# A change to a kernel

A Trainium2 kernel in raw Bass. Each change is traced through the code before it is run; then its result is given, and at the end why.

## The inputs

From the reference program:

~~~python
kernel_name = 'mk_adaln_d1_jaxref_r8_41a9a2'
_drawn_inputs = setup_inputs
def setup_inputs(seed: int=0):
    np.random.seed(seed)
    _w = jnp.asarray
    def _L0_attn_setup():
        import jax, jax.numpy as jnp
        import numpy as np
        NUM_HEADS = 16
        key = jax.random.key(seed)
        k1, k2, k3 = jax.random.split(key, 3)
        B, S, H = (2, 256, 256)
        x = jax.random.normal(k1, (B, S, H), dtype=jnp.float32)
        lim_qkv = (6.0 / (H + 3 * H)) ** 0.5
        lim_out = (6.0 / (H + H)) ** 0.5
        Wqkv = jax.random.uniform(k2, (3 * H, H), jnp.float32, -lim_qkv, lim_qkv)
        bqkv = jnp.zeros((3 * H,), jnp.float32)
        Wout = jax.random.uniform(k3, (H, H), jnp.float32, -lim_out, lim_out)
        bout = jnp.zeros((H,), jnp.float32)
        return {'x': x, 'Wqkv': Wqkv, 'bqkv': bqkv, 'Wout': Wout, 'bout': bout}
    _L0_attn_in = _L0_attn_setup()
    def _L0_ffn_setup():
        import jax, jax.numpy as jnp
        import numpy as np
        E, H, I = (8, 256, 512)
        TOP_K = 1
        B, S = (1, 256)
        key = jax.random.key(seed)
        ks = jax.random.split(key, 7)
        std = 0.02
        return {'hidden_states': jax.random.normal(ks[0], (B, S, H), dtype=jnp.float32), 'router_w': jax.random.normal(ks[1], (E, H), dtype=jnp.float32) * std, 'gate_up_proj': jax.random.normal(ks[2], (E, H, 2 * I), dtype=jnp.float32) * std, 'down_proj': jax.random.normal(ks[3], (E, I, H), dtype=jnp.float32) * std, 'shared_gate_w': jax.random.normal(ks[4], (H, I), dtype=jnp.float32) * std, 'shared_up_w': jax.random.normal(ks[5], (H, I), dtype=jnp.float32) * std, 'shared_down_w': jax.random.normal(ks[6], (I, H), dtype=jnp.float32) * std}
    _L0_ffn_in = _L0_ffn_setup()
    _L0_c = _w((lambda *s: np.random.randn(*s).astype(np.float32) * 0.05)(4, 256))
    _L0_wmod = _w((lambda *s: np.random.randn(*s).astype(np.float32) * 0.05)(256, 6 * 256) * 256 ** (-0.5))
    _d = {'L0_attn_x': _L0_attn_in['x'], 'L0_attn_Wqkv': _L0_attn_in['Wqkv'], 'L0_attn_bqkv': _L0_attn_in['bqkv'], 'L0_attn_Wout': _L0_attn_in['Wout'], 'L0_attn_bout': _L0_attn_in['bout'], 'L0_ffn_router_w': _L0_ffn_in['router_w'], 'L0_ffn_gate_up_proj': _L0_ffn_in['gate_up_proj'], 'L0_ffn_down_proj': _L0_ffn_in['down_proj'], 'L0_ffn_shared_gate_w': _L0_ffn_in['shared_gate_w'], 'L0_ffn_shared_up_w': _L0_ffn_in['shared_up_w'], 'L0_ffn_shared_down_w': _L0_ffn_in['shared_down_w'], 'L0_c': _L0_c, 'L0_wmod': _L0_wmod}
    _x0 = _d['L0_attn_x']
    _d['L0_attn_x'] = jax.random.normal(jax.random.fold_in(jax.random.key(seed), 1), (4, 512, 256), dtype=_x0.dtype)
    del _x0
    return _d
def setup_inputs(seed=0):
    import zlib
    import numpy as np
    out = dict(_drawn_inputs(seed))
    spreads = {'L0_attn_bqkv': (0.0, 0.309), 'L0_attn_bout': (0.0, 0.332)}
    factors = {'L0_ffn_router_w': 8.0,
     'L0_ffn_gate_up_proj': 8.0,
     'L0_ffn_down_proj': 8.0,
     'L0_ffn_shared_gate_w': 8.0,
     'L0_ffn_shared_up_w': 8.0,
     'L0_ffn_shared_down_w': 8.0}
    for name, (base, spread) in spreads.items():
        noise = np.random.default_rng([zlib.crc32(name.encode()), seed]).standard_normal(out[name].shape)
        drawn = base * np.exp(spread * noise) if base else spread * noise
        out[name] = jnp.asarray(drawn.astype(out[name].dtype))
    for name, factor in factors.items():
        out[name] = (out[name] * factor).astype(out[name].dtype)
    return out
~~~

## The kernel

This version passes the check below. Parts that the changes do not touch are left out, as marked.

~~~python
import numpy as np
import concourse.bass as bass
from concourse import mybir
from contextlib import ExitStack
F32, F16, BF16, I32 = mybir.dt.float32, mybir.dt.float16, mybir.dt.bfloat16, mybir.dt.int32
U32 = mybir.dt.uint32
ALU = mybir.AluOpType
ACT = mybir.ActivationFunctionType
AX = mybir.AxisListType
P = 128
B, S, H = 4, 512, 256
NH, HD = 16, 16
E, I = 8, 512
TT = S // P
NT = B * TT
KC = H // P
FC = I // P
RT = NT + E - 1
WS = 64.0
EPS = 1e-5
WE = KC * 2 * I + FC * H
WX = 2 * WE
ROW = 520
OOB = 1 << 20
NEG = -1e30
UNITS = 11
BU = 4 * UNITS
CUM = [4, 8, 10, 11]
STEP = 1024
GR = 8
YR = 4
NEAR = 3
GAP = 10240
DEEP = 1
POOL_UNITS = (9, 11, 13, 15)
NG = 4
def group_heads(g):
    return g % 2, 4 * (g // 2)
def place(e):
    return (E - e) * WX + (GAP if E - e >= NEAR else 0)
def query_units():
    return [(0, 0, 4), (1, 0, 2), (1, 2, 2)] + [(t, i, 1) for t in (2, 3) for i in range(4)]
def key_units():
    return [(0, i, 1) for i in range(4)] + [(1, i, 1) for i in range(4)] + [(2, 0, 2), (2, 2, 2), (3, 0, 4)]
SIDE = [(1, "max", 0, 1), (4, "v", 1, 0), (5, "stats1", 2, 0), (6, "v", 1, 1),
        (9, "attn", -1, 0), (10, "norm1", 2, 0), (11, "attn", -1, 1),
        (14, "turn", 2, 0), (16, "turn", 2, 1), (19, "out", -1, 0), (21, "out", -1, 1),
        (22, "stats2", -1, 0), (23, "qk", 2, 0), (25, "scale2", -1, 0), (25, "qk", 2, 1), (26, "max", 1, 0),
        (27, "scale2", -1, 1), (28, "parts2", -1, 0), (29, "scale2", -1, 2), (29, "qk", 2, 2),
        (30, "parts2", -1, 1), (31, "scale2", -1, 3), (31, "qk", 2, 3), (33, "parts2", -1, 2),
        (35, "parts2", -1, 3), (7, "bias", 0, 0), (38, "h2", -1, 0), (40, "h2", -1, 1),
        (42, "route", -1, 0)]
LAST = [(3, "up", 0, 0), (7, "hidden", 0, 0), (8, "up", 0, 1), (12, "hidden", 0, 1), (13, "up", 0, 2),
        (17, "hidden", 0, 2), (18, "up", 0, 3), (24, "hidden", 0, 3), (28, "down", 0, 0),
        (31, "down", 0, 1)]
def side_jobs(b, n):
    jobs = [(job, b + d, part) for at, job, d, part in SIDE if at == n and 0 <= b + d < B]
    if b == B - 1:
        jobs += [(job, c, part) for at, job, c, part in LAST if at == n]
    return jobs
def build(nc, x, wqkvT, bqkv, bqkc, woutT, bout, rwT, gup, down, sgw, suw, sdw, cT, wmod, out):
    ctx = ExitStack()
    with ctx:
        def sb(name, shape, dt=F32):
            return ctx.enter_context(nc.sbuf_tensor(name, shape, dt))
        def sem(name):
            return ctx.enter_context(nc.semaphore(name))
        qk_d = nc.dram_tensor("qk_d", [2, 2, NH, 3, HD, S], F16).ap()
        ng_d = nc.dram_tensor("ng_d", [2, 2, 2, 32, P], F16).ap()
        mod_d = nc.dram_tensor("mod_d", [B, 4 * H], F32).ap()
        gb_d = nc.dram_tensor("gb_d", [B, H], F32).ap()
        xs_d = nc.dram_tensor("xs_d", [RT * P, ROW // 2], U32).ap()
        W = sb("W", [P, (E + 1) * WX + GAP], F16)
        x_sb = sb("x_sb", [P, NT, H])
        row = sb("row", [P, NT, ROW], F16)
        row32 = row[:, :, :].bitcast(F32)
        h2T = sb("h2T", [P, 2, KC, B * S], F16)
        stage = sb("stage", [P, 3, STEP])
        ffn = W[:, NEAR * WX:NEAR * WX + GAP].bitcast(F32)
        probs = W[:, (E + 1) * WX:(E + 1) * WX + GAP].bitcast(F32)
        gbb = sb("gbb", [P, B, H])
        boutb = sb("boutb", [P, H])[:, :]
        bga = sb("bga", [P, H])[:, :]
        ident = sb("ident", [P, P])
        ident16 = sb("ident16", [P, P], F16)
        identb = sb("identb", [P, P], BF16)
        maskb = sb("maskb", [P, P], BF16)
        tri16 = sb("tri16", [P, P], F16)
        ones16 = sb("ones16", [P, P], F16)
        neghalf = sb("neghalf", [P, TT])
        iw_i = sb("iw_i", [P, E], I32)
        ij_i = sb("ij_i", [P, NT], I32)
        it_i = sb("it_i", [P, RT], I32)
        iw = sb("iw", [P, E])
        ij = sb("ij", [P, NT])
        it = sb("it", [P, RT])
        cs = sb("cs", [P, 2, KC, B])
        sac = sb("sac", [P, KC, B])
        cac = sb("cac", [P, KC, B])
        bqk = sb("bqk", [P, 4])
        st1 = sb("st1", [P, NT, 6])
        mv1 = sb("mv1", [P, NT, 2])
# ... lines 103 to 134 left out
        fill = fillb[:, :]
        at = [0]
        def early(cols, dt=F32):
            n = cols * (2 if dt == F32 else 1)
            v = W[:, at[0]:at[0] + n]
            at[0] += n
            return v.bitcast(F32) if dt == F32 else v
        wq16 = early(2 * KC * 3 * H, F16).rearrange("p (s k n) -> p s k n", s=2, k=KC)
        xn = early(TT * H).rearrange("p (t n) -> p t n", t=TT)
        h1 = early(2 * KC * S, F16).rearrange("p (s k n) -> p s k n", s=2, k=KC)
        h32 = early(KC * S).rearrange("p (k n) -> p k n", k=KC)
        q32 = h32
        bvb = early(H)
        qk16 = early(4 * 2 * S, F16).rearrange("p (a c n) -> p a c n", a=4, c=2)
        qs, ks, v1 = [], [], []
        for _ in range(2):
            qs.append(early(NH * S, F16).rearrange("p (h two n) -> p h two n", two=2, n=S))
            ks.append(early(NH // 2 * S, F16).rearrange("p (h n) -> p h n", n=S))
            v1.append(early(TT * NH * 17 + 16))
        wo16 = early(2 * KC * H, F16).rearrange("p (s k n) -> p s k n", s=2, k=KC)
        OTs = early(2 * S).rearrange("p (r n) -> p r n", r=2)
        an = early(TT * H).rearrange("p (t n) -> p t n", t=TT)
        aT = early(2 * KC * S, F16).rearrange("p (s k n) -> p s k n", s=2, k=KC)
        bc = early(2 * 3 * H).rearrange("p (r n) -> p r n", r=2)
        o1 = early(TT * H).rearrange("p (t n) -> p t n", t=TT)
        h2f = o1
        assert at[0] <= (E + 1) * WX
        pt_at = [0, 4 * 512, 4 * 896, 4 * 1152]
        PT = [probs[:, pt_at[j]:pt_at[j] + 4 * (S - P * j)].rearrange("p (i n) -> p i n", i=4)
              for j in range(TT)]
        wm = stage[:, :, :].rearrange("p a b -> p (a b)").rearrange("p (k n) -> p k n", k=KC)
        hs = h2T[:, :, :, :].rearrange("p a b c -> p (a b c)").bitcast(F32)
        wq_s = hs[:, 0:KC * 3 * H].rearrange("p (k n) -> p k n", k=KC)
# ... lines 168 to 178 left out
        bank = [ctx.enter_context(nc.psum_tensor(f"bank{i}", [P, 512], F32)) for i in range(8)]
        S0, S1, T0, T1, T2, OTb, M0, M1 = bank
        SB, TB, MB = [S0, S1], [T0, T1, T2], [M0, M1]
# ... lines 182 to 247 left out
        s_eld = [sem(f"s_eld{r}") for r in range(3)]
        s_eh = sem("s_eh")
        s_el = sem("s_el")
        s_elp = sem("s_elp")
# ... lines 252 to 284 left out
        QU, KU = query_units(), key_units()
        def side_bank(job, c, k):
            tail = {"attn": [T0, T1], "out": [T2, OTb], "h2": [T0, T1], "route": [T2]}
            head = {"turn": [M1, M0], "qk": [M1, M0, S0, S1]}
            if c == 0 and job in head:
                return head[job][k]
            return tail[job][k] if c == B - 1 and job in tail else M1
        def released(job, c, k):
            return {"down": (s_ye, TT * c + 2 * (k + 1)),
                    "max": (s_neg, 2 * c + k + 1), "v": (s_v, TT * c + 2 * (k + 1)),
                    "attn": (s_atl, KC * c + k + 1), "turn": (s_h32, KC * c + k + 1),
                    "out": (s_x2, TT * c + 2 * (k + 1)), "qk": (s_q32, 4 * c + k + 1),
                    "h2": ((s_hta, s_htd)[k % 2], c + 1), "route": (s_lg, c + 1)}[job]
        unit_list = [(E - i, u) for i in (0, 1, 2, 3, 4, 8, 5, 6, 7) for u in range(3)]
        def split_done(n):
            by_pool = n in POOL_UNITS
            return (s_elp if by_pool else s_el,
                    sum((m in POOL_UNITS) == by_pool for m in range(n + 1)))
        def up_banks(n):
            return (S0, S1) if n < FC * DEEP or n % 2 == 0 else (M0, M1)
        NU = len(unit_list)
        def early_splits(b, gr):
            if b == B - 2:
                return range(3 * gr // 2, 3 * (gr + 1) // 2)
            if b == B - 1:
                return range(6, 8) if gr == 0 else range(8, 9) if gr == 1 else range(0)
            return range(0)
        def ffn_splits(n):
            return (2, 1, 1, 1, 1, 1, 2, 2, 2, 2, 2, 1)[n - FC * DEEP]
# ... lines 314 to 317 left out
        def _(sp):
# ... lines 319 to 332 left out
            def qk_out(b, f):
                r = b % 2
                for a, j, part in ((0, 0, 0), (0, 2, 0), (1, 0, 2), (1, 1, 2), (0, 1, 1), (1, 2, 3)):
                    if (a, j) == (0, 0):
                        sp.wait_ge(s_qh, 4 * b + 2 * (f + 1))
                    if (a, j) == (0, 1):
                        sp.wait_ge(s_ql, 4 * b + 2 * (f + 1))
                    sp.dma_start(qk_d[r, a, 8 * f:8 * f + 8, j], qk16[:, part, f]).then_inc(s_qkw[r][f], 16)
            def stacks(b, f):
                r = b % 2
# ... lines 343 to 354 left out
            def mod_rows(b):
                r = b % 2
                if b >= 2:
                    sp.wait_ge(s_rl, TT * (b - 1))
                sp.dma_start(bc[:, r, :], mod_d[b, 0:3 * H].partition_broadcast(P)).then_inc(s_bc[r], 16)
            def maxima_out(b, f):
                sp.wait_ge(s_neg, 2 * b + f + 1)
                sp.dma_start(ng_d[b % 2, f].rearrange("s p q -> p s q"), negm[:, :, :]).then_inc(s_ngw, 16)
            def maxima(b, f):
                r = b % 2
                sp.wait_ge(s_ngw, 16 * (2 * b + f + 1))
                src = ng_d[r, f].rearrange("s (two i t) q -> two s i (t q)", two=2, i=4)
                for par in range(2):
                    sp.dma_start(qs[r][P - 2:P, 4 * f:4 * f + 4, par], src[par]).then_inc(s_ng[r][f], 16)
            def expert_load(n):
                e, u = unit_list[n]
                if n == 0:
                    sp.wait_ge(s_mp, 1)
                if n >= 3:
                    sp.wait_ge(*split_done(n - 3))
                dst = stage[:, n % 3, :]
                s = s_eld[n % 3]
                if e == E:
                    if u < 2:
                        sp.dma_start(dst[:, 0:I], sgw[u * P:(u + 1) * P, :]).then_inc(s, 16)
                        sp.dma_start(dst[:, I:2 * I], suw[u * P:(u + 1) * P, :]).then_inc(s, 16)
                    else:
                        sp.dma_start(dst.rearrange("p (f n) -> p f n", f=FC),
                                     sdw.rearrange("(f p) n -> p f n", p=P)).then_inc(s, 32)
                elif u < 2:
                    sp.dma_start(dst, gu_v[e, u]).then_inc(s, 32)
                else:
                    sp.dma_start(dst.rearrange("p (f n) -> p f n", f=FC), dn_v[e]).then_inc(s, 32)
            qk_out(0, 0)
# ... lines 389 to 419 left out
            def result(b):
                sp.wait_ge(s_x3, TT * (b + 1))
                sp.dma_start(out[b].rearrange("(t p) n -> p t n", p=P),
                             x_sb[:, TT * b:TT * (b + 1), :]).then_inc(s_out, 16)
# ... lines 424 to 443 left out
        def _(po):
            g = nc.gpsimd
            n_po = [0]
            def link(ins):
                n_po[0] += 1
                ins.then_inc(s_po, 1)
                po.wait_ge(s_po, n_po[0])
            link(g.memset(ident[:, :], 0.0))
            link(g.affine_select(out=ident[:, :], in_=ident[:, :], compare_op=ALU.not_equal, fill=1.0,
                                 base=0, pattern=[[-1, P]], channel_multiplier=1))
            g.tensor_copy(ident16[:, :], ident[:, :])
            g.memset(neghalf[:, :], -0.5).then_inc(s_const, 1)
            po.wait_ge(s_const, 1)
            def constants():
                link(g.tensor_copy(identb[:, :], ident[:, :]))
                link(g.memset(maskb[:, :], 0.0))
                g.affine_select(out=maskb[:, :], in_=maskb[:, :], compare_op=ALU.is_ge, fill=NEG,
                                base=0, pattern=[[-1, P]], channel_multiplier=1).then_inc(s_const, 1)
                po.wait_ge(s_const, 2)
                link(g.memset(v1[0], 1.0))
                g.memset(v1[1], 1.0).then_inc(s_const, 1)
                po.wait_ge(s_const, 3)
                link(g.memset(ks[1][32:64], 1.0))
                link(g.memset(ks[1][96:128], 1.0))
                g.memset(qs[1].rearrange("p h two n -> p (h two n)").bitcast(F32), 0.0).then_inc(s_const, 1)
                po.wait_ge(s_const, 4)
                link(g.memset(fill, 0.0))
                g.memset(fill[:, 514:516].bitcast(I32), OOB).then_inc(s_const, 1)
# ... lines 472 to 475 left out
                                base=-1, pattern=[[1, P]], channel_multiplier=-1)
                g.iota(iw_i[:, :], pattern=[[-1, E]], base=E, channel_multiplier=0)
                g.iota(ij_i[:, :], pattern=[[P, NT]], base=0, channel_multiplier=0)
                link(g.iota(it_i[:, :], pattern=[[1, RT]], base=0, channel_multiplier=0))
                g.tensor_copy(iw[:, :], iw_i[:, :])
                g.tensor_copy(ij[:, :], ij_i[:, :])
                g.tensor_copy(it[:, :], it_i[:, :])
                g.iota(row32[:, :, 257].bitcast(I32), pattern=[[P, NT]], base=0, channel_multiplier=1)
                g.iota(row32[:, :, 258].bitcast(I32), pattern=[[1, B], [0, TT]], base=0, channel_multiplier=0)
                link(g.memset(row32[:, :, 259], 0.0))
            def rstd(ve, mv, rs, b, ready, done):
                c = slice(TT * b, TT * (b + 1))
                po.wait_ge(ready, b + 1)
                link(g.tensor_scalar(ve[:, c], mv[:, c, 1], EPS, 0.0, ALU.add, ALU.add))
                g.tensor_tensor(rs[:, c], ve[:, c], neghalf[:, :], ALU.pow).then_inc(done, 1)
            def h_low(b, k):
                po.wait_ge(s_h32, KC * b + k + 1)
                if b and k == 0:
                    po.wait_ge(s_qkv, 6 * b)
                g.tensor_tensor(h1[:, 1, k], h32[:, k], h1[:, 0, k], ALU.subtract).then_inc(s_h1l, 1)
            def qk_low(b, u):
                po.wait_ge(s_q32, 4 * b + u + 1)
                if b and u % 2 == 0:
                    po.wait_ge(s_qkw[(b - 1) % 2][u // 2], 16 * 6 * ((b - 1) // 2 + 1))
                g.tensor_tensor(qk16[:, 2 * (u % 2) + 1, u // 2], q32[:, u % 2],
                                qk16[:, 2 * (u % 2), u // 2], ALU.subtract).then_inc(s_ql, 1)
            def bias_x(b):
                po.wait_ge(s_bc[b % 2], 16 * (b // 2 + 1))
                po.wait_ge(s_xn, TT * (b + 1))
                if b == 0:
                    po.wait_ge(s_bias, 48)
                link(g.tensor_tensor(bga, boutb, bc[:, b % 2, 0:H], ALU.mult))
                for t in range(TT):
                    i = g.tensor_tensor(x_sb[:, TT * b + t], x_sb[:, TT * b + t], bga, ALU.add)
                link(i)
                g.tensor_copy(ve1[0:1, 0:1], ve1[0:1, 0:1]).then_inc(s_xb, 1)
            def mask(G, j):
                po.wait_ge(s_exp, UNITS * G + CUM[j])
                d = PT[j][:, :, 0:P]
                g.affine_select(out=d, in_=d, compare_op=ALU.is_ge, fill=0.0, base=0,
                                pattern=[[0, 4], [1, P]], channel_multiplier=-1).then_inc(s_msk, 1)
            def modulate2(b, t):
                po.wait_ge(s_hm, TT * b + t + 1 - (2 if b == B - 1 else 0))
                link(g.tensor_tensor(h2f[:, t], h2f[:, t], bc[:, b % 2, 2 * H:3 * H], ALU.mult))
                g.tensor_tensor(h2f[:, t], h2f[:, t], bc[:, b % 2, H:2 * H], ALU.add).then_inc(s_h2, 1)
            rstd(ve1, mv1, rs1, 0, s_mv, s_rstd)
            h_low(0, 0)
            h_low(0, 1)
            for u in range(4):
                qk_low(0, u)
            constants()
            for b in range(-1, B):
                for n in range(BU):
                    if b >= 0 and n % UNITS + 1 in CUM:
                        mask(NG * b + n // UNITS, CUM.index(n % UNITS + 1))
                    for job, c, k in side_jobs(b, n):
                        if job == "stats1":
                            rstd(ve1, mv1, rs1, c, s_mv, s_rstd)
                        elif job == "turn":
                            h_low(c, k)
                        elif job == "qk":
                            qk_low(c, k)
                        elif job == "stats2":
                            rstd(ve2, mv2, rs2, c, s_mv2, s_rstd2)
                        elif job == "scale2":
                            modulate2(c, k)
                        elif job == "bias":
                            bias_x(c)
            def split_low(n):
                e, u = unit_list[n]
                c = place(e) + STEP * u
                po.wait_ge(s_eh, n + 1)
                link(g.tensor_scalar(stage[:, n % 3, :], stage[:, n % 3, :], WS, 0.0, ALU.mult, ALU.add))
                g.tensor_tensor(W[:, c + WE:c + WE + STEP], stage[:, n % 3, :], W[:, c:c + STEP],
                                ALU.subtract).then_inc(s_elp, 1)
            split_low(POOL_UNITS[0])
            rstd(ve2, mv2, rs2, B - 1, s_mv2, s_rstd2)
            for t in (2, 3):
                modulate2(B - 1, t)
            for n in POOL_UNITS[1:]:
                split_low(n)
            po.wait_ge(s_pos, 1)
            po.wait_ge(s_srow, 1)
            po.wait_ge(s_fill, 16)
            for n in range(NT):
                g.indirect_dma_start(xs_d, bass.IndirectOffsetOnAxis(ap=pos_i[:, n:n + 1].bitcast(U32), axis=0),
                                     row[:, n, :].bitcast(U32), None).then_inc(s_sct, 16)
            def gate_rows(r):
                po.wait_ge(s_ld[r % NT], 16 * (r // NT + 1))
                if r == 0:
                    po.wait_ge(s_u, FC * B)
                if r >= GR:
                    po.wait_ge(s_rye, r - GR + 1)
                g.indirect_dma_start(gbr[r % GR], None, gb_d,
                                     bass.IndirectOffsetOnAxis(ap=row32[:, r % NT, 258:259].bitcast(U32), axis=0)
                                     ).then_inc(s_gbr[r % GR], 16)
            for r in range(4):
                gate_rows(r)
            po.wait_ge(s_out, 16 * B)
            for r in range(RT):
                po.wait_ge(s_rye, r + 1)
                g.indirect_dma_start(out.rearrange("b s n -> (b s) n"),
                                     bass.IndirectOffsetOnAxis(ap=row32[:, r % NT, 257:258].bitcast(U32), axis=0),
                                     ry[r % YR], None, bounds_check=B * S - 1, oob_is_err=False,
                                     compute_op=ALU.add).then_inc(s_add, 16)
                if r + 4 < RT:
                    gate_rows(r + 4)
                po.wait_ge(s_add, 16 * (r + 1))
        @block.scalar
        def _(ac):
            a = nc.scalar
            ac.wait_ge(s_c, 16)
            a.activation(cs[:, 1], cs[:, 0], ACT.Silu).then_inc(s_sc, 1)
            ac.wait_ge(s_wq, 16)
            a.activation(wq16[:, 0], wq_s, ACT.Copy, scale=WS).then_inc(s_wh, 1)
            def other_high():
                ac.wait_ge(s_wo, 32)
                a.activation(wo16[:, 0], wo_s, ACT.Copy, scale=WS).then_inc(s_wh, 1)
                a.activation(rw16[:, 0], rw_s[:, :, :], ACT.Copy, scale=WS).then_inc(s_wh, 1)
            def h_parts(b, k):
                ac.wait_ge(s_xt, KC * b + k + 1)
                if b == 0 and k == 0:
                    ac.wait_ge(s_col, 1)
                if b and k == 0:
                    ac.wait_ge(s_qkv, 6 * b)
                    ac.wait_ge(s_ql, 4 * b)
                for dst, s in ((h1[:, 0, k], s_h1h), (h32[:, k], s_h32)):
                    a.activation(dst, side_bank("turn", b, k)[:, :], ACT.Identity, bias=sac[:, k, b:b + 1],
                                 scale=cac[:, k, b:b + 1]).then_inc(s, 1)
            def qk_parts(b, u):
# ... lines 606 to 608 left out
                if u >= 2:
                    ac.wait_ge(s_ql, 4 * b + u - 1)
                else:
                    ac.wait_ge(s_h1l, KC * (b + 1))
                isk = u % 2
                for dst, s in ((qk16[:, 2 * isk, u // 2], s_qh), (q32[:, u % 2], s_q32)):
                    a.activation(dst, side_bank("qk", b, u)[:, :], ACT.Identity,
                                 bias=bqk[:, 2 * isk + u // 2:2 * isk + u // 2 + 1],
                                 scale=1.0 / WS if isk else 0.25 / WS).then_inc(s, 1)
            def exps(N):
                G, n = N // UNITS, N % UNITS
                j, i, m = KU[n]
                w = S - P * j
                ac.wait_ge(s_st, N + 1)
                if i == 0 and G:
                    ac.wait_ge(s_pv, 4 * (G - 1) + j + 1)
                a.activation(PT[j][:, i:i + m, :],
                             TB[N % 3][:, 0:m * w].rearrange("p (i n) -> p i n", i=m),
                             ACT.Exp).then_inc(s_exp, 1)
            def outs(G):
                ac.wait_ge(s_pv, 4 * G + 4)
                if G >= 2:
                    ac.wait_ge(s_rt, G - 1)
                a.activation(OTs[:, G % 2], OTb[:, :], ACT.Copy).then_inc(s_ote, 1)
            def attn_high(b, k):
                ac.wait_ge(s_at, KC * b + k + 1)
                if b and k == 0:
                    ac.wait_ge(s_o, TT * b)
                a.activation(aT[:, 0, k], side_bank("attn", b, k)[:, :], ACT.Copy).then_inc(s_ath, 1)
            def rows_high(b, t):
                n = TT * b + t
                if b == B - 1 and t < 2:
                    ac.wait_ge(s_h2v, t + 1)
                elif b == B - 1:
                    ac.wait_ge(s_h2, n - 1)
                else:
                    ac.wait_ge(s_h2, n + 1)
                a.activation(row[:, n, 0:H], h2f[:, t], ACT.Copy).then_inc(s_rh, 1)
            def h2_high(b):
                ac.wait_ge(s_ht, 2 * b + 1)
                a.activation(h2T[:, 0, :, S * b:S * (b + 1)],
                             side_bank("h2", b, 0)[:, :].bitcast(F16).rearrange("p (k n) -> p k n", k=KC),
                             ACT.Copy).then_inc(s_hta, 1)
            def split_high(n):
                e, u = unit_list[n]
                ac.wait_ge(s_eld[n % 3], 32 * (n // 3 + 1))
                if n == 0:
# ... lines 656 to 664 left out
                elif n == 21:
                    ac.wait_ge(s_rl, NT)
                c = place(e) + STEP * u
                a.activation(W[:, c:c + STEP], stage[:, n % 3, :],
                             ACT.Copy, scale=WS).then_inc(s_eh, 1)
            def silu(n):
                ac.wait_ge(s_g, n + 1)
                if n == 0:
                    ac.wait_ge(s_pv, 16 * (B - 1))
                if n >= 2:
                    ac.wait_ge(s_hid, n - 1)
                deep = n < FC * DEEP
                a.activation(g32[:, n % 2], up_banks(n)[0][:, :], ACT.Tanh if deep else ACT.Silu,
                             scale=0.5 / WS if deep else 1.0 / WS).then_inc(s_silu, 1)
            def hidden_high(n):
                ac.wait_ge(s_hid, n + 1)
                if n >= FC and n % FC == 0:
                    ac.wait_ge(s_y, TT * (n // FC))
                a.activation(hT[:, 0, n % FC], hid[:, n % 2], ACT.Copy).then_inc(s_hh, 1)
# ... lines 684 to 688 left out
            for b in range(-1, B):
                for n in range(BU):
                    G = NG * b + n // UNITS
                    if b >= 0:
                        exps(BU * b + n)
                    if n % UNITS == 4 and G > 0:
                        outs(G - 1)
                    for job, c, k in side_jobs(b, n):
# ... lines 697 to 708 left out
                        elif job == "hidden":
                            hidden_high(FC * c + k)
                    if n % UNITS == 8:
                        for u in early_splits(b, n // UNITS):
                            split_high(u)
            outs(NG * B - 1)
# ... lines 715 to 734 left out
            def routed_high(r):
                ac.wait_ge(s_rht, r + 1)
                if r >= 2:
                    ac.wait_ge(s_ry, r - 1)
                a.activation(rhT[:, r % 2, 0].rearrange("p f n -> p (f n)"), T1[:, :],
                             ACT.Copy).then_inc(s_rhh, 1)
# ... lines 741 to 750 left out
        def _(ve):
            v = nc.vector
            n_dv = [0]
            def link(ins):
                n_dv[0] += 1
                ins.then_inc(s_dv, 1)
                ve.wait_ge(s_dv, n_dv[0])
            def stats1(b):
                ve.wait_ge(s_x[b], 16)
                for t in range(TT):
                    i = v.bn_stats(st1[:, TT * b + t], x_sb[:, TT * b + t])
                link(i)
                for t in range(TT):
                    i = v.bn_aggr(mv1[:, TT * b + t], st1[:, TT * b + t])
                i.then_inc(s_mv, 1)
            def norm1(b):
                ve.wait_ge(s_rstd, b + 1)
                ve.wait_ge(s_mv, b + 1)
                if b:
                    ve.wait_ge(s_xt, KC * b)
                for t in range(TT):
                    n = TT * b + t
                    v.tensor_scalar(xn[:, t], x_sb[:, n], mv1[:, n, 0:1], rs1[:, n:n + 1],
                                    ALU.subtract, ALU.mult).then_inc(s_xn, 1)
            def v_out(b, k):
                ve.wait_ge(s_qkv, 6 * b + 5 + k)
                if k == 0 and b == 0:
                    ve.wait_ge(s_const, 3)
                if k == 0 and b >= 2:
                    ve.wait_ge(s_pv, 16 * (b - 1))
                for t in (2 * k, 2 * k + 1):
                    dst = v1[b % 2][:, NH * 17 * t:NH * 17 * (t + 1)].rearrange("p (h d) -> p h d", d=17)
                    src = M1[:, H * (t % 2):H * (t % 2 + 1)].rearrange("p (h d) -> p h d", d=HD)
                    v.scalar_tensor_tensor(dst[:, :, 0:HD], src, 1.0 / WS,
                                           bvb.rearrange("p (h d) -> p h d", d=HD),
                                           ALU.mult, ALU.add).then_inc(s_v, 1)
            def modulation_columns():
                ve.wait_ge(s_mc, 1)
                ve.wait_ge(s_bias, 48)
                v.tensor_copy(sac[:, :, :], T2[:, 0:8].rearrange("p (k b) -> p k b", k=KC))
                v.tensor_scalar(cac[:, :, :], T2[:, 8:16].rearrange("p (k b) -> p k b", k=KC),
                                1.0, None, ALU.add)
                v.tensor_scalar(bqk[:, 0:2], bqk[:, 0:2], 0.25, None, ALU.mult).then_inc(s_col, 1)
            def modulation_rows(part):
                if part == 0:
                    ve.wait_ge(s_mp, 1)
# ... lines 797 to 810 left out
            def low_qkv():
                ve.wait_ge(s_wh, 1)
                v.scalar_tensor_tensor(wq16[:, 1], wq_s, WS, wq16[:, 0], ALU.mult,
                                       ALU.subtract).then_inc(s_wl, 1)
            def low_others():
                ve.wait_ge(s_wh, 3)
                v.scalar_tensor_tensor(wo16[:, 1], wo_s, WS, wo16[:, 0], ALU.mult, ALU.subtract)
                v.scalar_tensor_tensor(rw16[:, 1], rw_s[:, :, :], WS, rw16[:, 0], ALU.mult,
                                       ALU.subtract).then_inc(s_wl, 1)
            def maxima(N):
                b, gr = N // BU, N % BU // UNITS
                t, i, m = QU[N % UNITS]
                w = P * (t + 1)
                par, hp0 = group_heads(gr)
                ve.wait_ge(s_s1, N + 1)
                if N % BU == 0 and b >= 2:
                    ve.wait_ge(s_mt, 2 * (b - 1))
                v.tensor_reduce(mx_v[:, b % 2, hp0 // 4, par, i:i + m, t],
                                SB[N % 2][:, 0:m * w].rearrange("p (i n) -> p i n", i=m),
                                AX.X, ALU.max).then_inc(s_mx, 1)
            def negate(b, f):
                ve.wait_ge(s_mt, 2 * b + f + 1)
                if b or f:
                    ve.wait_ge(s_ngw, 16 * (2 * b + f))
                link(v.tensor_scalar(negm[:, 0], M1[0:32, 0:P], -1.0, None, ALU.mult))
                v.scalar_tensor_tensor(negm[:, 1], M1[0:32, 0:P], -1.0, negm[:, 0], ALU.mult,
                                       ALU.subtract).then_inc(s_neg, 1)
            def normalise(G):
                b, gr = G // NG, G % NG
                ve.wait_ge(s_rt, G + 1)
                if b and gr == 0:
                    ve.wait_ge(s_at, KC * b)
                src = M0[:, :].rearrange("p (t i d) -> p t i d", t=TT, i=4)
                r = rec[:, G % 2, :].rearrange("p (t i) -> p t i", t=TT)
                link(v.reciprocal(r, src[:, :, :, HD]))
                par, hp0 = group_heads(gr)
                dst = an.rearrange("p t (h two d) -> p two t h d", two=2, d=HD)[:, par, :, hp0:hp0 + 4]
                v.tensor_tensor(dst, src[:, :, :, 0:HD], r.unsqueeze(3).to_broadcast([P, TT, 4, HD]),
                                ALU.mult).then_inc(s_nrm, 1)
            def attn_low(b, k):
                ve.wait_ge(s_ath, KC * b + k + 1)
                if b and k == 0:
                    ve.wait_ge(s_o, TT * b)
                v.tensor_tensor(aT[:, 1, k], side_bank("attn", b, k)[:, :], aT[:, 0, k],
                                ALU.subtract).then_inc(s_atl, 1)
            def residual(b, k):
                for t in (2 * k, 2 * k + 1):
                    n = TT * b + t
                    if t % 2 == 0:
                        ve.wait_ge(s_o, n + 2)
                    if t == 0:
                        ve.wait_ge(s_xb, b + 1)
                        if b:
                            ve.wait_ge(s_rl, TT * b)
                    link(v.scalar_tensor_tensor(o1[:, t], side_bank("out", b, k)[:, H * (t % 2):H * (t % 2 + 1)],
                                                1.0 / WS, bc[:, b % 2, 0:H], ALU.mult, ALU.mult))
                    v.tensor_tensor(x_sb[:, n], x_sb[:, n], o1[:, t], ALU.add).then_inc(s_x2, 1)
            def stats2(b):
                ve.wait_ge(s_x2, TT * (b + 1))
                for t in range(TT):
                    i = v.bn_stats(st2[:, TT * b + t], x_sb[:, TT * b + t])
                link(i)
                for t in range(TT):
                    i = v.bn_aggr(mv2[:, TT * b + t], st2[:, TT * b + t])
                i.then_inc(s_mv2, 1)
            def scale2(b, t):
                n = TT * b + t
                ve.wait_ge(s_mv2, b + 1)
                ve.wait_ge(s_rstd2, b + 1)
                v.tensor_scalar(h2f[:, t], x_sb[:, n], mv2[:, n, 0:1], rs2[:, n:n + 1],
                                ALU.subtract, ALU.mult).then_inc(s_hm, 1)
            def modulate2(b, t):
                ve.wait_ge(s_hm, TT * (b + 1))
                link(v.tensor_tensor(h2f[:, t], h2f[:, t], bc[:, b % 2, 2 * H:3 * H], ALU.mult))
                v.tensor_tensor(h2f[:, t], h2f[:, t], bc[:, b % 2, H:2 * H], ALU.add).then_inc(s_h2v, 1)
            def rows_low(b, t):
                n = TT * b + t
                ve.wait_ge(s_rh, n + 1)
                v.tensor_tensor(row[:, n, H:2 * H], h2f[:, t], row[:, n, 0:H], ALU.subtract).then_inc(s_rl, 1)
            def h2_low(b):
                ve.wait_ge(s_ht, 2 * b + 2)
                v.tensor_copy(h2T[:, 1, :, S * b:S * (b + 1)],
                              side_bank("h2", b, 1)[:, :].bitcast(F16).rearrange("p (k n) -> p k n", k=KC)
                              ).then_inc(s_htd, 1)
            def logits(b):
                ve.wait_ge(s_r, b + 1)
                v.tensor_scalar(lg[:, TT * b:TT * (b + 1), :],
                                side_bank("route", b, 0)[:, 0:TT * E].rearrange("p (t e) -> p t e", t=TT),
                                1.0 / WS, None, ALU.mult).then_inc(s_lg, 1)
            def split_low(n):
                e, u = unit_list[n]
                if n in POOL_UNITS:
                    return
                ve.wait_ge(s_eh, n + 1)
                c = place(e) + STEP * u
                v.scalar_tensor_tensor(W[:, c + WE:c + WE + STEP], stage[:, n % 3, :], WS,
                                       W[:, c:c + STEP], ALU.mult, ALU.subtract).then_inc(s_el, 1)
            def hidden(n):
                ve.wait_ge(s_silu, n + 1)
# ... lines 910 to 920 left out
            def hidden_low(n):
                ve.wait_ge(s_hh, n + 1)
                ve.wait_ge(s_hid, n + 1)
                if n >= FC and n % FC == 0:
                    ve.wait_ge(s_y, TT * (n // FC))
                v.tensor_tensor(hT[:, 1, n % FC], hid[:, n % 2], hT[:, 0, n % FC], ALU.subtract).then_inc(s_hl, 1)
            def add_shared(n):
                ve.wait_ge(s_ye, n + 1)
                v.tensor_tensor(x_sb[:, n], x_sb[:, n], yo[:, n % 2], ALU.add).then_inc(s_x3, 1)
            def shared_out(b, half):
                for t in (2 * half, 2 * half + 1):
# ... lines 932 to 954 left out
            for b in range(-1, B):
                for n in range(BU):
                    G = NG * b + n // UNITS
# ... lines 958 to 1011 left out
            def slots():
# ... lines 1013 to 1030 left out
                link(v.tensor_scalar(tef[:, :], tef[:, :], -float(WX), float(E * WX), ALU.mult, ALU.add))
                v.tensor_tensor(te_i[:, :], tef[:, :], teg[:, :], ALU.add).then_inc(s_te, 1)
                ve.wait_ge(s_sg, 1)
                v.tensor_scalar(row32[:, :, 256], srow[:, :], 1.0 / WS, None, ALU.mult).then_inc(s_srow, 1)
            split = 9
            for n in range(FC * DEEP, NT):
# ... lines 1037 to 1070 left out
            def rows_in(r):
                ve.wait_ge(s_rxt, r + 1)
                if r >= 2:
                    ve.wait_ge(s_ru, r - 1)
                v.tensor_copy(xT[r % 2], T0[:, 0:256].bitcast(F16)).then_inc(s_rxe, 1)
            def routed_low(r):
                ve.wait_ge(s_rhh, r + 1)
                v.tensor_tensor(rhT[:, r % 2, 1].rearrange("p f n -> p (f n)"), T1[:, :],
                                rhT[:, r % 2, 0].rearrange("p f n -> p (f n)"), ALU.subtract).then_inc(s_rhl, 1)
            def routed_out(r):
                ve.wait_ge(s_ry, r + 1)
                ve.wait_ge(s_gbr[r % GR], 16 * (r // GR + 1))
                if r >= YR:
                    ve.wait_ge(s_add, 16 * (r - YR + 1))
                v.scalar_tensor_tensor(ry[r % YR], [T2, OTb][r % 2][:, 0:H], 1.0 / WS, gbr[r % GR],
                                       ALU.mult, ALU.mult).then_inc(s_rye, 1)
# ... lines 1087 to 1105 left out
        def _(pe):
            t_ = nc.tensor
            def split_mm(outp, pairs, **kw):
                prods = [p for (ah, al, bh, bl) in pairs for p in ((ah, bh), (ah, bl), (al, bh))]
                for n, (l, r) in enumerate(prods):
                    i = t_.matmul(outp, l, r, start=(n == 0), stop=(n == len(prods) - 1), **kw)
                return i
            def modulation_columns():
                pe.wait_ge(s_sc, 1)
                pe.wait_ge(s_wm, 16)
                for c in range(4):
                    for k in range(KC):
                        i = t_.matmul(T2[:, 4 * c:4 * c + 4], wm[:, k, P * c:P * (c + 1)], cs[:, 1, k],
                                      start=(k == 0), stop=(k == KC - 1))
                i.then_inc(s_mc, 1)
            def modulation_rows():
                pe.wait_ge(s_wmr, 16)
                for c, bk in enumerate((T0, T1)):
                    for k in range(KC):
                        i = t_.matmul(bk[0:B, :], cs[:, 1, k], wm[:, k, 512 * (c + 1):512 * (c + 2)],
                                      start=(k == 0), stop=(k == KC - 1))
                i.then_inc(s_mp, 1)
            last_job = []
            def take_bank(job, c, k):
                if last_job:
                    pe.wait_ge(*released(*last_job[-1]))
                last_job.append((job, c, k))
            def turn(b, k):
                pe.wait_ge(s_xn, TT * (b + 1))
                for t in range(TT):
                    i = t_.transpose(side_bank("turn", b, k)[:, P * t:P * (t + 1)], xn[:, t, P * k:P * (k + 1)], ident[:, :])
                i.then_inc(s_xt, 1)
            def project_qk(b, u):
                pe.wait_ge(s_wl, 1)
                pe.wait_ge(s_h1l, KC * (b + 1))
                c = H * (u % 2) + P * (u // 2)
                split_mm(side_bank("qk", b, u)[:, :], [(wq16[:, 0, k, c:c + P], wq16[:, 1, k, c:c + P], h1[:, 0, k], h1[:, 1, k])
                                    for k in range(KC)]).then_inc(s_qkv, 1)
            def project_v(b, half):
                for t in (2 * half, 2 * half + 1):
                    sl = slice(P * t, P * (t + 1))
                    i = split_mm(M1[:, H * (t % 2):H * (t % 2 + 1)],
                                 [(h1[:, 0, k, sl], h1[:, 1, k, sl], wq16[:, 0, k, 2 * H:3 * H],
                                   wq16[:, 1, k, 2 * H:3 * H]) for k in range(KC)])
                i.then_inc(s_qkv, 1)
# ... lines 1151 to 1171 left out
            def max_turn(b, f):
                pe.wait_ge(s_mx, BU * b + BU // 2 * (f + 1))
                t_.transpose(M1[0:32, 0:P], mx[:, b % 2, f], ident[:, :]).then_inc(s_mt, 1)
# ... lines 1175 to 1207 left out
            def turn_out(G):
                pe.wait_ge(s_ote, G + 1)
                if G:
                    pe.wait_ge(s_nrm, G)
                for t in range(TT):
                    q = t_.transpose(M0[:, P * t:P * (t + 1)], OTs[:, G % 2, P * t:P * (t + 1)], ident[:, :])
                q.then_inc(s_rt, 1)
            def attn_turn(b, k):
                pe.wait_ge(s_nrm, NG * (b + 1))
                if b == B - 1:
                    pe.wait_ge(s_exp, BU * B)
                for t in range(TT):
                    q = t_.transpose(side_bank("attn", b, k)[:, P * t:P * (t + 1)],
                                     an[:, t, P * k:P * (k + 1)], ident[:, :])
                q.then_inc(s_at, 1)
            def output(b, half):
                pe.wait_ge(s_atl, KC * (b + 1))
                if b == 0:
                    pe.wait_ge(s_wl, 2)
                for t in (2 * half, 2 * half + 1):
                    sl = slice(P * t, P * (t + 1))
                    split_mm(side_bank("out", b, half)[:, H * (t % 2):H * (t % 2 + 1)],
                             [(aT[:, 0, k, sl], aT[:, 1, k, sl], wo16[:, 0, k], wo16[:, 1, k])
                              for k in range(KC)]).then_inc(s_o, 1)
            def h2_turn(b, part):
                pe.wait_ge(s_rl, TT * (b + 1))
                o = side_bank("h2", b, part)[:, :].bitcast(F16)
                for k in range(KC):
                    for t in range(TT):
                        q = t_.transpose(o[:, S * k + P * t:S * k + P * (t + 1)],
                                         row[:, TT * b + t, H * part + P * k:H * part + P * (k + 1)],
                                         ident16[:, :])
                q.then_inc(s_ht, 1)
            def router(b):
                pe.wait_ge(s_hta, b + 1)
                pe.wait_ge(s_htd, b + 1)
                for t in range(TT):
                    sl = slice(S * b + P * t, S * b + P * (t + 1))
                    q = split_mm(side_bank("route", b, 0)[:, E * t:E * (t + 1)],
                                 [(h2T[:, 0, k, sl], h2T[:, 1, k, sl], rw16[:, 0, k], rw16[:, 1, k])
                                  for k in range(KC)])
                q.then_inc(s_r, 1)
            def we(e, part, k_or_f, lo, n, is_down=False):
                c = place(e) + part * WE + (KC * 2 * I + H * k_or_f if is_down else 2 * I * k_or_f) + lo
                return W[:, c:c + n]
# ... lines 1253 to 1298 left out
            for b in range(-1, B):
                for n in range(BU):
                    G = NG * b + n // UNITS
# ... lines 1302 to 1376 left out
            def rows_turn(r):
                pe.wait_ge(s_ld[r % NT], 16 * (r // NT + 1))
                if r:
                    pe.wait_ge(s_rxe, r)
                if r < 2:
                    pe.wait_ge(s_ye, (TT * (B - 2) if r == 0 else TT * (B - 1)) + 1)
                o = T0[:, 0:256].bitcast(F16)
                for c in range(4):
                    q = t_.transpose(o[:, P * c:P * (c + 1)], row[:, r % NT, P * c:P * (c + 1)], ident16[:, :])
                q.then_inc(s_rxt, 1)
            def up_half(r, off, half, bk, s):
                pairs = []
                for k in range(KC):
                    c = 2 * I * k + half
                    pairs.append((xT[r % 2][:, P * k:P * (k + 1)], xT[r % 2][:, H + P * k:H + P * (k + 1)],
                                  W[:, bass.ds(off + c, I)], W[:, bass.ds(off + (c + WE), I)]))
                split_mm(bk[:, :], pairs).then_inc(s, 1)
            def hidden_turn(r):
                pe.wait_ge(s_rhid, r + 1)
                if r:
                    pe.wait_ge(s_rhl, r)
                else:
                    pe.wait_ge(s_ye, NT)
                for f in range(FC):
                    q = t_.transpose(T1[:, P * f:P * (f + 1)], hid[:, r % 2, P * f:P * (f + 1)], ident[:, :])
                q.then_inc(s_rht, 1)
            def down_rows(r, off):
                pe.wait_ge(s_rhl, r + 1)
                if r >= 2:
                    pe.wait_ge(s_rye, r - 1)
                pairs = []
                for f in range(FC):
                    c = KC * 2 * I + H * f
                    pairs.append((rhT[:, r % 2, 0, f], rhT[:, r % 2, 1, f],
                                  W[:, bass.ds(off + c, H)], W[:, bass.ds(off + (c + WE), H)]))
                split_mm([T2, OTb][r % 2][:, 0:H], pairs).then_inc(s_ry, 1)
            rows_turn(0)
            pe.wait_ge(s_te, 1)
            pe.wait_ge(s_el, NU - len(POOL_UNITS))
            pe.wait_ge(s_elp, len(POOL_UNITS))
            offs = {}
            for r in range(RT + 1):
# ... lines 1419 to 1437 left out
_INS = ["x", "wqkvT", "bqkv", "bqkc", "woutT", "bout", "rwT", "gup", "down", "sgw", "suw", "sdw", "cT", "wmod"]
def kernel(L0_attn_x, L0_attn_Wqkv, L0_attn_bqkv, L0_attn_Wout, L0_attn_bout, L0_ffn_router_w,
# ... lines 1440 to 1451 left out
    for name in _INS:
        a = np.ascontiguousarray(given[name])
        arrays["in_" + name] = a
        args.append(nc.dram_tensor("in_" + name, a.shape, mybir.dt.from_np(a.dtype), kind="ExternalInput").ap())
    args.append(nc.dram_tensor("out_0", (B, S, H), F32, kind="ExternalOutput").ap())
# ... lines 1457 to 1460 left out
~~~

## The check

Each version is built for the chip and then run in the instruction-level simulator with its race detector on. The run must end, and the outputs must be finite and agree with the reference within bounds. A version can fail by a data race, a semaphore race, a deadlock, NaN or inf, wrong values, a read of memory that it has not written, or a refusal by the build. The simulator fills memory that was never written with NaN and refuses most reads of bytes that still belong to an earlier tile.

## Change 1, to the kernel above

~~~diff
--- before.py
+++ after.py
@@ -32,7 +32,7 @@
 NEAR = 3
 GAP = 10240
 DEEP = 1
-POOL_UNITS = (9, 11, 13, 15)
+POOL_UNITS = (1, 3, 5, 9, 11, 13, 15)
 NG = 4
 def group_heads(g):
     return g % 2, 4 * (g // 2)
@@ -54,7 +54,9 @@
         (17, "hidden", 0, 2), (18, "up", 0, 3), (24, "hidden", 0, 3), (28, "down", 0, 0),
         (31, "down", 0, 1)]
 def side_jobs(b, n):
-    jobs = [(job, b + d, part) for at, job, d, part in SIDE if at == n and 0 <= b + d < B]
+    early = 6 if b < 0 else 0
+    jobs = [(job, b + d, part) for at, job, d, part in SIDE
+            if at - (early if d == 2 and at > 8 else 0) == n and 0 <= b + d < B]
     if b == B - 1:
         jobs += [(job, c, part) for at, job, c, part in LAST if at == n]
     return jobs
@@ -518,6 +520,13 @@
                 po.wait_ge(s_hm, TT * b + t + 1 - (2 if b == B - 1 else 0))
                 link(g.tensor_tensor(h2f[:, t], h2f[:, t], bc[:, b % 2, 2 * H:3 * H], ALU.mult))
                 g.tensor_tensor(h2f[:, t], h2f[:, t], bc[:, b % 2, H:2 * H], ALU.add).then_inc(s_h2, 1)
+            def split_low(n):
+                e, u = unit_list[n]
+                c = place(e) + STEP * u
+                po.wait_ge(s_eh, n + 1)
+                link(g.tensor_scalar(stage[:, n % 3, :], stage[:, n % 3, :], WS, 0.0, ALU.mult, ALU.add))
+                g.tensor_tensor(W[:, c + WE:c + WE + STEP], stage[:, n % 3, :], W[:, c:c + STEP],
+                                ALU.subtract).then_inc(s_elp, 1)
             rstd(ve1, mv1, rs1, 0, s_mv, s_rstd)
             h_low(0, 0)
             h_low(0, 1)
@@ -528,6 +537,10 @@
                 for n in range(BU):
                     if b >= 0 and n % UNITS + 1 in CUM:
                         mask(NG * b + n // UNITS, CUM.index(n % UNITS + 1))
+                    if n % UNITS == 8:
+                        for u in early_splits(b, n // UNITS):
+                            if u in POOL_UNITS:
+                                split_low(u)
                     for job, c, k in side_jobs(b, n):
                         if job == "stats1":
                             rstd(ve1, mv1, rs1, c, s_mv, s_rstd)
@@ -541,18 +554,11 @@
                             modulate2(c, k)
                         elif job == "bias":
                             bias_x(c)
-            def split_low(n):
-                e, u = unit_list[n]
-                c = place(e) + STEP * u
-                po.wait_ge(s_eh, n + 1)
-                link(g.tensor_scalar(stage[:, n % 3, :], stage[:, n % 3, :], WS, 0.0, ALU.mult, ALU.add))
-                g.tensor_tensor(W[:, c + WE:c + WE + STEP], stage[:, n % 3, :], W[:, c:c + STEP],
-                                ALU.subtract).then_inc(s_elp, 1)
-            split_low(POOL_UNITS[0])
+            split_low(9)
             rstd(ve2, mv2, rs2, B - 1, s_mv2, s_rstd2)
             for t in (2, 3):
                 modulate2(B - 1, t)
-            for n in POOL_UNITS[1:]:
+            for n in (11, 13, 15):
                 split_low(n)
             po.wait_ge(s_pos, 1)
             po.wait_ge(s_srow, 1)
~~~

### Trace

1. The diff, hunk by hunk.
 - `POOL_UNITS` gains 1, 3 and 5. This alters `split_done`, Vector's skip in `split_low`, and the final PE counts on `s_el` and `s_elp`.
 - `side_jobs` moves jobs with `d == 2 and at > 8` six steps earlier when `b < 0`. The jobs that can match are norm1, turn and qk for batch 1, which touch xn, h1, h32, qk16 and bank M1.
 - Pool's `split_low` is defined before the loop, with its body unchanged (stage, W, `s_eh`, `s_elp`).
 - Pool's loop calls `split_low(u)` at `n % UNITS == 8` for early units on Pool.
 - The tail calls `split_low(9)`, then 11, 13 and 15 by literal.

2. Unit counts. `early_splits` with B=4 gives, at b=2, gr 0: {0}, gr 1: {1,2}, gr 2: {3}, gr 3: {4,5}. At b=3 it gives gr 0: {6,7}, gr 1: {8}. Pool therefore issues 1, 3 and 5 at b=2 (n=19, 30, 41), then 9, 11, 13 and 15 in the tail. `s_elp` reaches 7, and `pe.wait_ge(s_elp, len(POOL_UNITS))` asks 7. Vector keeps 27−7=20, and `NU - len(POOL_UNITS)` asks 20. The literals name each unit once, so these counts agree.

3. Stage reuse. Unit 4 reloads slot 1 after `split_done(1)`, which is now (`s_elp`, 1). Unit 6 reloads slot 0 after `split_done(3)` = (`s_elp`, 2). Unit 8 reloads slot 2 after `split_done(5)` = (`s_elp`, 3). Pool's in-place `tensor_scalar` on the slot follows `po.wait_ge(s_eh, n + 1)`, so ScalarE's read of that slot has completed. `link` then orders that write before the subtract. All operands are in SBUF, so Pool touches no PSUM. The reuse holds.

4. Do the new Pool writes hit early views that only Vector's order protected? The early offsets are wq16 0–3072, xn 3072–5120, h1 5120–7168, h32 7168–9216, bvb 9216–9728, qk16 9728–13824. Unit 1 low writes 4096–5120 (xn). Unit 3 low writes 9216–10240 (bvb and the start of qk16). Unit 5 low writes 11264–12288 (qk16).
 The reader of bvb is Vector's `v_out`, last used for batch 3 at b=2, n=6. Unit 3's load waits `split_done(0)`, which is `s_el` ≥ 1 from Vector's own `split_low(0)`. The Trainium skill gives Vector a strict FIFO queue, and unit 0 belongs after n=8, although Vector's call site is left out. From there load, `s_eld`, ScalarE and `s_eh` lead to Pool. For qk16 the readers are the qk_out DMAs and Pool's `qk_low`. Part of `split_high`'s waits (lines 656 to 664) and `stacks` are left out, so the DMA side stays unsettled.

5. Can Pool's new waits block a ScalarE job that precedes them? At b=2, Pool reaches `split_low(1)` at n=19 after the masks up to n=18. ScalarE issues `split_high(1)` at n=19 after its side jobs. At n=19 and n=30 Pool has no side job of its own, and at n=41 none either. `parts2` at n=30 needs `s_h2` from Pool's `scale2` at n=27, earlier on Pool. No printed cycle arises here. Whether `shared_up` waits on `s_el` with its own constants is left out.

6. The shifted schedule at b=−1, by hand. Here `early = 6` and d=2 gives c=1. The jobs fall as follows:
 - n=4: ("v", 0, 0) and norm1, since 10−6=4
 - n=5: stats1, since 5 > 8 is false and it stays
 - n=6: ("v", 0, 1)
 - n=8 and 10: turn
 - n=17, 19, 23 and 25: qk
 - n=26: ("max", 0, 0)
 norm1 of batch 1 now stands one step before stats1 of batch 1. In the passing code stats1 was at 5 and norm1 at 10.

7. Does that reversal matter? On Vector, `norm1(1)` begins with `ve.wait_ge(s_rstd, b + 1)` and `ve.wait_ge(s_mv, b + 1)`, so both must reach 2. `s_mv` is incremented once per batch, by the last `bn_aggr` of `stats1` (`i.then_inc(s_mv, 1)`), also on Vector. `s_rstd` reaches 2 from Pool's `rstd(ve1, mv1, rs1, c, s_mv, s_rstd)` in the stats1 job, after `po.wait_ge(ready, b + 1)`, which is `s_mv` ≥ 2.
 With Vector following `side_jobs`, it stops at n=4 of b=−1 with `s_mv` = 1, and the only instruction that raises it to 2 sits at n=5 behind the stalled wait. A strict FIFO queue cannot pass it. Pool is then stuck at its own n=5, and PE's `turn(1, 0)` waits for `s_xn` ≥ 8, which norm1 supplies.

8. Could Vector's dispatch avoid it? The loop body (in lines 958 to 1011) is left out, and so are lines 932 to 954 ahead of the loop, so a stats1(1) placed before the loop is not excluded. But the stats1 entry is the one Pool dispatches at n=5. ScalarE and Pool print the common pattern `for job, c, k in side_jobs(b, n)`, and Vector's printed header `for b in range(-1, B)` / `for n in range(BU)` is the same. Both norm1 and stats1 are Vector functions named by SIDE.

9. The remaining shifted jobs. At n=8 `turn(1,0)` follows v at 6, so `s_qkv` can reach 4+2=6, which `h_parts(1,0)` asks for. `s_ql` ≥ 4 comes from Pool's four `qk_low(0, u)` before the loop. `take_bank` follows `last_job` in PE's own order, so M1 is handed over in any schedule. `qk_low(1, u)` waits `s_qkw[0]` ≥ 96, a DMA count for batch 0 that SP supplies. These close, apart from SP's hidden loop.

10. Weighing. The counts, stage slots and engine legality hold. The DMA reads of qk16 against Pool's writes remain open on unseen lines. The fault met first, on every schedule if Vector walks `side_jobs`, is norm1 of batch 1 waiting for a statistic queued behind it on the same engine. It stands in the first sweep, long before any expert split. The forecast is a hang, with doubt only from the unprinted Vector dispatch.

Verdict before the run: it deadlocks (chance of passing: 12 in 100).

### Result

The version deadlocked.

~~~text
DeadlockException: Deadlock detected!
simulate(): machine quiescent with 15 timeline(s) still parked — deadlock:
  Core 0: DVE waits for PL, PL waits for DVE.
  Core 0: DVE is stuck at I-1950 (EventSemaphore, just before kernel.py:779): s_rstd (Sem124) is 1 and must be >= 2. PL I-402 (TensorTensor, kernel.py:492) would add 1, but comes 1 instruction after I-400, where PL is stuck; 2 more instructions would add to it.
  Core 0: PL is stuck at I-400 (TensorScalarPtr, kernel.py:491): s_mv (Sem123) is 1 and must be >= 2. DVE I-1966 (BNStatsAggregate, kernel.py:770) would add 1, but comes 13 instructions after I-1950, where DVE is stuck; 2 more instructions would add to it.
  Core 0: PE is stuck at I-3425 (Matmult, kernel.py:1173): s_mx (Sem145) is 5 and must be >= 6. DVE I-1956 (TensorReduce, kernel.py:834) would add 1, but comes 5 instructions after I-1950, where DVE is stuck; 170 more instructions would add to it
~~~

## Trying a fix

Steps 6 and 7 found it. DVE I-1950 is `norm1(1)` parked on `s_rstd` 2; PL I-400 is the `rstd` of `stats1(1)`, parked on `s_mv` 2, which DVE I-1966 would raise. `10 - 6 = 4` precedes `stats1` at 5; a floor of 5 restores SIDE order.

~~~diff
--- before.py
+++ after.py
@@ -57,5 +57,5 @@
     early = 6 if b < 0 else 0
     jobs = [(job, b + d, part) for at, job, d, part in SIDE
-            if at - (early if d == 2 and at > 8 else 0) == n and 0 <= b + d < B]
+            if (max(5, at - early) if d == 2 and at > 8 else at) == n and 0 <= b + d < B]
     if b == B - 1:
         jobs += [(job, c, part) for at, job, c, part in LAST if at == n]
~~~

Only `norm1(1)` moves, from step 4 to 5, where SIDE lists `stats1` first; `turn` stays at 8 and 10, `qk` at 17 to 25, before `max` at 26. For `b >= 0` the floor changes nothing. The hang hid the rest of the run: the left-out SP loop, its loads, and the waits around Pool's splits of units 1, 3 and 5 could still fail. The printed counts agree, so a pass is somewhat likelier than not. Chance of passing: 66 in 100.

The patched version passed the check.

The run confirms that the floor of 5 closes the fault, and that the left-out SP loop and Pool's splits of units 1, 3 and 5 hold in the simulator; the patched version was not run on a chip. It cures the order without adding a wait. It gives up one step of `norm1(1)`'s shift; `turn` and `qk` keep all six. The literal 5 copies the `stats1` entry of `SIDE`, so a later move of that entry would need it changed.

## Why change 1 failed

The deciding rule rests on the Trainium skill's PSUM page, which calls the Vector queue strict FIFO: a wait cannot be met by an instruction queued behind it, even when the signal passes through another engine. Before the change, `stats1` at 5 and `norm1` at 10 protected these waits. A chip would hang as well, by the code's waits and the FIFO queue; not run.

The trace in hindsight. Step 7 decided it, and the message bears it out; it and step 8 assumed the left-out Vector dispatch, which the result confirms.

Step 9, "M1 is handed over in any schedule": false. `take_bank` waits on `released`, and after v(0, 1) that is `s_v` ≥ 4, supplied by `v_out(0, 1)` at n=6, behind the parked norm1 here.

Step 4's open DMA reads of qk16 and step 5's unseen `shared_up` waits are settled for the simulator only: the patched version keeps the Pool units and differs from the failing one in one line.

To carry over. When a change moves some entries of a job table earlier by a filter, recompute each entry's new position and check that every producer (here stats1) still precedes its consumer (norm1) on the same in-order engine, including where the wait passes through another engine.
